# GNN layer plus top-2 MoE FFN in raw Bass: on-chip edge bucketing, indexed scatter and gather, and a five-engine pipeline over node pairs

A Trainium2 kernel in raw Bass, reviewed for correctness before it was run.

## The reference

~~~python
import numpy as np
import jax
import jax.numpy as jnp
def _softmax(x, axis=-1):
    return jax.nn.softmax(x, axis=axis)
def _gelu(x):
    return jax.nn.gelu(x, approximate=True)
def _silu(x):
    return jax.nn.silu(x)
def _sigmoid(x):
    return jax.nn.sigmoid(x)
def _layernorm(x, axis=-1, eps=1e-05):
    m = jnp.mean(x, axis=axis, keepdims=True)
    v = jnp.var(x, axis=axis, keepdims=True)
    return (x - m) / jnp.sqrt(v + eps)
def _scatter_add(tgt, idx, src, axis=0):
    return tgt.at[idx].add(src)
def _segment_sum(src, seg, n):
    return jax.ops.segment_sum(src, seg, n)
kernel_name = 'mk_gnn_ffn_d1_gnn_r8_d35bf4'
def setup_inputs(seed: int=0):
    np.random.seed(seed)
    _w = jnp.asarray
    def _rec_inputs():
        import jax
        import jax.numpy as jnp
        _gk = jax.random.key(seed)
        x = -0.0002117 + 1 * jax.random.normal(jax.random.fold_in(_gk, 1), (6250, 256), jnp.float32)
        src = jax.random.randint(jax.random.fold_in(_gk, 2), (100000,), 0, 6250, jnp.int32)
        dst = jax.random.randint(jax.random.fold_in(_gk, 3), (100000,), 0, 6250, jnp.int32)
        _o = jnp.argsort(dst, stable=True)
        src = src[_o]
        dst = dst[_o]
        edge_weight = jax.random.uniform(jax.random.fold_in(_gk, 12), (100000,), jnp.float32, 0.0, 0.999999)
        return (x, src, dst, edge_weight)
    x, src, dst, edge_weight = _rec_inputs()
    def _L0_gnn_setup():
        import jax, jax.numpy as jnp
        import numpy as np
        N_NODES = 12500
        N_EDGES = 200000
        D = 256
        key = jax.random.key(seed)
        ks = jax.random.split(key, 8)
        h6_all = jax.random.normal(ks[0], (N_NODES, D), dtype=jnp.float32)
        edge_index = jax.random.randint(ks[1], (2, N_EDGES), 0, N_NODES, dtype=jnp.int64)
        edge_weight = jax.random.uniform(ks[2], (N_EDGES,), dtype=jnp.float32)
        s = 1.0 / np.sqrt(D)
        W = jax.random.normal(ks[3], (D, D), dtype=jnp.float32) * s
        b = jnp.zeros((D,), dtype=jnp.float32)
        W1 = jax.random.normal(ks[4], (D, D), dtype=jnp.float32) * s
        b1 = jnp.zeros((D,), dtype=jnp.float32)
        W2 = jax.random.normal(ks[5], (D, D), dtype=jnp.float32) * s
        b2 = jnp.zeros((D,), dtype=jnp.float32)
        return {'h6_all': h6_all, 'edge_index': edge_index, 'edge_weight': edge_weight, 'W': W, 'b': b, 'W1': W1, 'b1': b1, 'W2': W2, 'b2': b2}
    _L0_gnn_all = _L0_gnn_setup()
    _L0_gnn_in = {k: v for k, v in _L0_gnn_all.items() if k in ('W', 'b', 'W1', 'b1', 'W2', 'b2')}
    del _L0_gnn_all
    def _L0_ffn_setup():
        import jax, jax.numpy as jnp
        import numpy as np
        NUM_EXPERTS = 8
        TOP_K = 2
        B, S, D = (8, 1024, 256)
        def _moe(tokens, router_w, w1, b1, w2, b2):
            N = tokens.shape[0]
            E = router_w.shape[0]
            logits = tokens.astype(jnp.float32) @ router_w.astype(jnp.float32).T
            probs = jax.nn.softmax(logits, axis=-1)
            rw, re = jax.lax.top_k(probs, TOP_K)
            if TOP_K > 1:
                rw = rw / jnp.maximum(rw.sum(-1, keepdims=True), 1e-12)
            rw = rw.astype(tokens.dtype)
            combine = jnp.zeros((N, E), tokens.dtype).at[jnp.arange(N)[:, None], re].set(rw)
            out = tokens
            for e in range(E):
                h = jax.nn.gelu(tokens @ w1[e] + b1[e], approximate=False)
                y = h @ w2[e] + b2[e]
                out = out + combine[:, e:e + 1] * y
            return out
        key = jax.random.key(seed)
        ks = jax.random.split(key, 4)
        scale = 1.0 / np.sqrt(D).astype(np.float32)
        return {'input_embeddings': jax.random.normal(ks[0], (B, S, D), jnp.float32), 'router_w': jax.random.normal(ks[1], (NUM_EXPERTS, D), jnp.float32) * scale, 'w1': jax.random.normal(ks[2], (NUM_EXPERTS, D, D), jnp.float32) * scale, 'b1': jnp.zeros((NUM_EXPERTS, D), jnp.float32), 'w2': jax.random.normal(ks[3], (NUM_EXPERTS, D, D), jnp.float32) * scale, 'b2': jnp.zeros((NUM_EXPERTS, D), jnp.float32)}
    _L0_ffn_all = _L0_ffn_setup()
    _L0_ffn_in = {k: v for k, v in _L0_ffn_all.items() if k in ('router_w', 'w1', 'b1', 'w2', 'b2')}
    del _L0_ffn_all
    return {'x': x, 'src': src, 'dst': dst, 'edge_weight': edge_weight, 'L0_gnn_W': _L0_gnn_in['W'], 'L0_gnn_b': _L0_gnn_in['b'], 'L0_gnn_W1': _L0_gnn_in['W1'], 'L0_gnn_b1': _L0_gnn_in['b1'], 'L0_gnn_W2': _L0_gnn_in['W2'], 'L0_gnn_b2': _L0_gnn_in['b2'], 'L0_ffn_router_w': _L0_ffn_in['router_w'], 'L0_ffn_w1': _L0_ffn_in['w1'], 'L0_ffn_b1': _L0_ffn_in['b1'], 'L0_ffn_w2': _L0_ffn_in['w2'], 'L0_ffn_b2': _L0_ffn_in['b2']}
def reference(x, src, dst, edge_weight, L0_gnn_W, L0_gnn_b, L0_gnn_W1, L0_gnn_b1, L0_gnn_W2, L0_gnn_b2, L0_ffn_router_w, L0_ffn_w1, L0_ffn_b1, L0_ffn_w2, L0_ffn_b2):
    import jax
    import jax.numpy as jnp
    def _L0_gnn_ref(h6_all, edge_index, edge_weight, W, b, W1, b1, W2, b2):
        import jax, jax.numpy as jnp
        import numpy as np
        N_NODES = 12500
        N_EDGES = 200000
        D = 256
        N = h6_all.shape[0]
        row, col = (edge_index[0], edge_index[1])
        sl = jnp.arange(N, dtype=edge_index.dtype)
        row_sl = jnp.concatenate([row, sl])
        col_sl = jnp.concatenate([col, sl])
        ew_sl = jnp.concatenate([edge_weight, jnp.ones((N,), dtype=edge_weight.dtype)])
        deg = jax.ops.segment_sum(ew_sl, row_sl, num_segments=N)
        dinv = jnp.where(deg > 0, jax.lax.rsqrt(deg), 0.0)
        norm = dinv[row_sl] * ew_sl * dinv[col_sl]
        xw = h6_all @ W
        msgs = xw[col_sl] * norm[:, None]
        h7 = jax.ops.segment_sum(msgs, row_sl, num_segments=N) + b
        h = jax.nn.relu(h7 @ W1 + b1)
        out = h @ W2 + b2
        return out
    def _L0_ffn_ref(input_embeddings, router_w, w1, b1, w2, b2):
        import jax, jax.numpy as jnp
        import numpy as np
        NUM_EXPERTS = 8
        TOP_K = 2
        B, S, D = (8, 1024, 256)
        def _moe(tokens, router_w, w1, b1, w2, b2):
            N = tokens.shape[0]
            E = router_w.shape[0]
            logits = tokens.astype(jnp.float32) @ router_w.astype(jnp.float32).T
            probs = jax.nn.softmax(logits, axis=-1)
            rw, re = jax.lax.top_k(probs, TOP_K)
            if TOP_K > 1:
                rw = rw / jnp.maximum(rw.sum(-1, keepdims=True), 1e-12)
            rw = rw.astype(tokens.dtype)
            combine = jnp.zeros((N, E), tokens.dtype).at[jnp.arange(N)[:, None], re].set(rw)
            out = tokens
            for e in range(E):
                h = jax.nn.gelu(tokens @ w1[e] + b1[e], approximate=False)
                y = h @ w2[e] + b2[e]
                out = out + combine[:, e:e + 1] * y
            return out
        b, s, d = input_embeddings.shape
        tokens = input_embeddings.reshape(b * s, d)
        return _moe(tokens, router_w, w1, b1, w2, b2).reshape(b, s, d)
    edge_index = jnp.stack([src, dst])
    x = x + _L0_gnn_ref(_layernorm(x, axis=-1), edge_index, edge_weight, L0_gnn_W, L0_gnn_b, L0_gnn_W1, L0_gnn_b1, L0_gnn_W2, L0_gnn_b2)
    x = x + _L0_ffn_ref(_layernorm(x, axis=-1)[None], L0_ffn_router_w, L0_ffn_w1, L0_ffn_b1, L0_ffn_w2, L0_ffn_b2)[0]
    return x
_drawn_inputs = setup_inputs
def setup_inputs(seed=0):
    import zlib
    import numpy as np
    out = dict(_drawn_inputs(seed))
    spreads = {'L0_gnn_b': (0.0, 0.1),
     'L0_gnn_b1': (0.0, 0.1),
     'L0_gnn_b2': (0.0, 0.1),
     'L0_ffn_b1': (0.0, 0.33),
     'L0_ffn_b2': (0.0, 0.1)}
    factors = {}
    for name, (base, spread) in spreads.items():
        noise = np.random.default_rng([zlib.crc32(name.encode()), seed]).standard_normal(out[name].shape)
        drawn = base * np.exp(spread * noise) if base else spread * noise
        out[name] = jnp.asarray(drawn.astype(out[name].dtype))
    for name, factor in factors.items():
        out[name] = (out[name] * factor).astype(out[name].dtype)
    return out
~~~

## The kernel

A first version; none has passed the check yet.

The kernel buckets 100,000 edges by 125-node source tile. It counts them with one-hot matmuls, ranks them with prefix matmuls, scatters 12-byte records to DRAM, and reads these back as a tile-ordered table. Normalised features times W, scaled by the inverse root degree, go to a DRAM table. Rows of it are gathered through an eight-group ring and summed per tile by selector matmuls. The GNN MLP of one node pair is interleaved with the eight experts of the previous pair, using hand-counted semaphores on all engines.

~~~python
import concourse.bass as bass
from concourse import mybir
from contextlib import ExitStack
NODES, D, EDGES, EXPERTS = 6250, 256, 100000, 8
P = 128
KD = D // P
TILE = 125
TILES = NODES // TILE
PAIRS = TILES // 2
BLOCK = 8
COLS = -(-EDGES // (P * BLOCK)) * BLOCK
BLOCKS = COLS // BLOCK
FULL = EDGES // COLS
REST = EDGES - FULL * COLS
GROUP = 4
SHIFT = 9
RING = 8
GROUPS = -(-(COLS // GROUP + TILES) // RING) * RING
SLOT_TILES = GROUPS * GROUP
COUNT_COLS = 56
COUNT_STEPS = COLS // COUNT_COLS
EPS = 1e-5
def build(nc, x, src, dst, edge_weight, gnn_w, gnn_b, gnn_w1, gnn_b1, gnn_w2, gnn_b2,
          router_w, w1, b1, w2, b2, out):
    f32, bf16, i32, u32 = mybir.dt.float32, mybir.dt.bfloat16, mybir.dt.int32, mybir.dt.uint32
    ALU, ACT, AX = mybir.AluOpType, mybir.ActivationFunctionType, mybir.AxisListType
    ds = bass.ds
    assert GROUP * P == 1 << SHIFT and COLS % COUNT_COLS == 0 and BLOCKS % 2 == 0
    records = nc.dram_tensor("records", [P, SLOT_TILES * 3], f32, kind="Internal").ap()
    xw_table = nc.dram_tensor("xw_table", [NODES, D], f32, kind="Internal").ap()
    x_v = x.rearrange("(t p) d -> p t d", p=TILE)
    out_v = out.rearrange("(t p) d -> p t d", p=TILE)
    table_v = xw_table.rearrange("(t p) d -> p t d", p=TILE)
    record_rows = records.rearrange("p (t r) -> (p t) r", r=3)
    ctx = ExitStack()
    with ctx:
        def sb(name, shape, dt=f32):
            return ctx.enter_context(nc.sbuf_tensor(name, shape, dt))
        def sem(name):
            return ctx.enter_context(nc.semaphore(name))
        ident = sb("ident", [P, P])
        before = sb("before", [P, P], bf16)
        ones = sb("ones", [P, P], bf16)
        zeros = sb("zeros", [P, 2 * D], bf16)
        tile_ids = sb("tile_ids", [P, TILES])
        row_ids = sb("row_ids", [P, TILE])
        expert_ids = sb("expert_ids", [P, EXPERTS])
        rows = sb("rows", [P, RING * GROUP, D])
        spare = [rows[:, :, :].rearrange("p t d -> p (t d)"), 0]
        def early(n):
            spare[1] += n
            assert spare[1] <= RING * GROUP * D
            return spare[0][:, spare[1] - n:spare[1]]
        count_hot = early(COUNT_COLS * TILES).bitcast(bf16).rearrange("p (u c b) -> p u c b", u=2, b=TILES)
        hot_w = early(2 * BLOCK * TILES).rearrange("p (u c b) -> p u c b", u=2, b=TILES)
        row_hot = early(2 * BLOCK * TILE).rearrange("p (u c b) -> p u c b", u=2, b=TILE)
        ranks = early(BLOCK * TILES).rearrange("p (c b) -> p c b", b=TILES)
        picked = early(BLOCK * TILES).rearrange("p (c b) -> p c b", b=TILES)
        src_i = sb("src_i", [P, COLS], i32)
        dst_i = sb("dst_i", [P, COLS], i32)
        weight = sb("weight", [P, COLS])
        src_f = sb("src_f", [P, COLS])
        tile_f = sb("tile_f", [P, COLS])
        tile_i = src_i
        row_f = sb("row_f", [P, COLS])
        rec = sb("rec", [P, 2, BLOCK, 3])
        slot = sb("slot", [P, COLS], i32)
        hot = sb("hot", [P, 2, BLOCK + 1, TILES], bf16)
        slot_now = sb("slot_now", [P, 2, BLOCK], i32)
        index = sb("index", [P, RING, GROUP], i32)
        counts = sb("counts", [P, TILES])
        groups_i = sb("groups_i", [P, TILES], i32)
        groups_f = sb("groups_f", [P, TILES])
        cum = sb("cum", [P, TILES])
        first_f = sb("first_f", [P, TILES])
        end_i = sb("end_i", [P, TILES], i32)
        first_i = sb("first_i", [P, TILES], i32)
        total_i = sb("total_i", [P, 1], i32)
        start = sb("start", [P, TILES])
        pos_f = sb("pos_f", [P, BLOCK])
        pos_i = sb("pos_i", [P, BLOCK], i32)
        lane_i = sb("lane_i", [P, BLOCK], i32)
        at_i = sb("at_i", [P, BLOCK], i32)
        deg = sb("deg", [TILE, TILES])
        positive = sb("positive", [TILE, TILES])
        dinv = sb("dinv", [TILE, TILES])
        w_sb = sb("w_sb", [P, KD, D])
        w1_sb = sb("w1_sb", [P, KD, D])
        w2_sb = sb("w2_sb", [P, KD, D])
        router_sb = sb("router_sb", [P, KD, EXPERTS])
        ew1 = sb("ew1", [P, EXPERTS, KD, D])
        ew2 = sb("ew2", [P, EXPERTS, KD, D])
        eb1 = sb("eb1", [P, EXPERTS, KD])
        eb2 = sb("eb2", [EXPERTS, D])
        b_bc = sb("b_bc", [TILE, D])
        b1_col = sb("b1_col", [P, KD])
        b2_bc = sb("b2_bc", [TILE, D])
        x_in = sb("x_in", [TILE, 2, D])
        xn = sb("xn", [TILE, 2, D])
        xn_t = sb("xn_t", [P, KD, 2 * TILE])
        xw = sb("xw", [TILE, TILES, D])
        meta = sb("meta", [P, SLOT_TILES, 3])
        select = sb("select", [P, GROUP, TILE])
        h7 = sb("h7", [TILE, 2, D])
        h7_t = sb("h7_t", [P, KD, 2 * TILE])
        r1_t = sb("r1_t", [P, KD, 2 * TILE])
        x1 = sb("x1", [TILE, 2, D])
        stats = sb("stats", [TILE, 2, 6])
        moments = sb("moments", [TILE, 2, 2])
        rstd = sb("rstd", [TILE, 2])
        var = sb("var", [TILE, 2])
        root_t = sb("root_t", [TILE, TILES])
        tok = sb("tok", [TILE, 2, D])
        tok_new = sb("tok_new", [P, KD, 2 * TILE])
        tok_t = sb("tok_t", [P, KD, 2 * TILE])
        top = sb("top", [TILE, 2])
        shifted = sb("shifted", [TILE, 2, EXPERTS])
        expo = sb("expo", [TILE, 2, EXPERTS])
        esum = sb("esum", [TILE, 2])
        probs = sb("probs", [TILE, 2, EXPERTS])
        best = sb("best", [TILE, 2, 8])
        best_at = sb("best_at", [TILE, 2, 8], u32)
        best_f = sb("best_f", [TILE, 2, 8])
        two = sb("two", [TILE, 2])
        share = sb("share", [TILE, 2, 2])
        second = sb("second", [TILE, 2, EXPERTS])
        comb_new = sb("comb_new", [TILE, 2, EXPERTS])
        comb = sb("comb", [TILE, 2, EXPERTS])
        comb_t = sb("comb_t", [EXPERTS, 2 * TILE])
        hid = sb("hid", [P, 2, KD, 2 * TILE])
        acc = sb("acc", [TILE, 2, D])
        out_sb = sb("out_sb", [TILE, 2, D])
        def bank(name):
            return ctx.enter_context(nc.psum_tensor(name, [P, 512], f32))
        ps_sum, ps_tp, ps_m1, ps_o2 = bank("ps_sum"), bank("ps_tp"), bank("ps_m1"), bank("ps_o2")
        ps_g = [bank("ps_g0"), bank("ps_g1")]
        ps_y = [bank("ps_y0"), bank("ps_y1")]
        ps_count = ps_sum[:, 0:BLOCK * TILES]
        ps_rank = [ps_g[u][:, 0:(BLOCK + 1) * TILES].rearrange("p (c b) -> p c b", b=TILES) for u in range(2)]
        ps_deg = ps_y[0][0:TILE, 0:TILES]
        def halves(ps):
            return ps[:, 0:KD * 2 * TILE].rearrange("p (k n) -> p k n", k=KD)
        def nodes(ps):
            return ps[0:TILE, :].rearrange("p (s d) -> p s d", s=2)
        s_const = sem("s_const")
        s_pad = sem("s_pad")
        s_zero = sem("s_zero")
        s_fill = sem("s_fill")
        s_src, s_dst, s_wt = sem("s_src"), sem("s_dst"), sem("s_wt")
        s_weights = sem("s_weights")
        s_chain = sem("s_chain")
        s_settle, s_settle_pool = sem("s_settle"), sem("s_settle_pool")
        s_hotc = sem("s_hotc")
        s_counted = sem("s_counted")
        s_base = sem("s_base")
        s_hot = sem("s_hot")
        s_ranked = sem("s_ranked")
        s_degd = sem("s_degd")
        s_rchain = sem("s_rchain")
        s_slot = sem("s_slot")
        s_row = sem("s_row")
        s_now = sem("s_now")
        s_index = sem("s_index")
        s_scat = [sem(f"s_scat{u}") for u in range(2)]
        s_xin = sem("s_xin")
        s_xused = sem("s_xused")
        s_tchain = sem("s_tchain")
        s_xn = sem("s_xn")
        s_xnt = sem("s_xnt")
        s_xnts = sem("s_xnts")
        s_xwp = sem("s_xwp")
        s_xw = sem("s_xw")
        s_table = sem("s_table")
        s_meta = sem("s_meta")
        s_rows = [sem(f"s_rows{u}") for u in range(GROUP)]
        s_sel = sem("s_sel")
        s_used = sem("s_used")
        s_sum = sem("s_sum")
        s_h7 = sem("s_h7")
        s_h7t, s_h7ts = sem("s_h7t"), sem("s_h7ts")
        s_m1, s_r1 = sem("s_m1"), sem("s_r1")
        s_o2, s_x1 = sem("s_o2"), sem("s_x1")
        s_xp = sem("s_xp")
        s_achain = sem("s_achain")
        s_bchain = sem("s_bchain")
        s_tok, s_tokt, s_tokn, s_tokc = sem("s_tok"), sem("s_tokt"), sem("s_tokn"), sem("s_tokc")
        s_log, s_shift, s_exp = sem("s_log"), sem("s_shift"), sem("s_exp")
        s_comb, s_ct, s_cts, s_by, s_acc = sem("s_comb"), sem("s_ct"), sem("s_cts"), sem("s_by"), sem("s_acc")
        s_g, s_gelu = sem("s_g"), sem("s_gelu")
        s_y = sem("s_y")
        s_yused = sem("s_yused")
        s_out, s_store = sem("s_out"), sem("s_store")
        WEIGHT_LOADS = 12
        block = ctx.enter_context(nc.Block())
        @block.sync
        def _(sp):
            sp.wait_ge(s_pad, 3)
            lots = [(0, FULL // 16 * 16, COLS), (FULL // 16 * 16, FULL, COLS), (FULL, FULL + 1, REST)]
            for arr, tile, s in ((src, src_i, s_src), (edge_weight, weight, s_wt), (dst, dst_i, s_dst)):
                for lo, hi, n in lots:
                    sp.dma_start(tile[lo:hi, 0:n],
                                 arr[lo * COLS:(hi - 1) * COLS + n].rearrange("(p c) -> p c", c=n)).then_inc(s, 16)
            sp.wait_ge(s_zero, 1)
            sp.dma_start(records, meta[:, :, :].rearrange("p t r -> p (t r)")).then_inc(s_fill, 16)
            def load_x(pair, s):
                sp.dma_start(x_in[:, :, :], x_v[:, ds(pair * 2, 2), :]).then_inc(s, 16)
            sp.dma_start(w_sb[:, :, :], gnn_w.rearrange("(k p) d -> p k d", p=P)).then_inc(s_weights, 16)
            sp.dma_start(w1_sb[:, :, :], gnn_w1.rearrange("(k p) d -> p k d", p=P)).then_inc(s_weights, 16)
            sp.dma_start(w2_sb[:, :, :], gnn_w2.rearrange("(k p) d -> p k d", p=P)).then_inc(s_weights, 16)
            for k in range(KD):
                sp.dma_start(router_sb[:, k, :], router_w[:, k * P:(k + 1) * P].rearrange("e p -> p e"),
                             allow_slow_non_contiguous=True).then_inc(s_weights, 16)
            sp.dma_start(ew1[:, :, :, :], w1.rearrange("e (k p) d -> p e k d", p=P)).then_inc(s_weights, 16)
            sp.dma_start(ew2[:, :, :, :], w2.rearrange("e (k p) d -> p e k d", p=P)).then_inc(s_weights, 16)
            sp.dma_start(eb2[:, :], b2).then_inc(s_weights, 16)
            sp.dma_start(b_bc[:, :], gnn_b.partition_broadcast(TILE)).then_inc(s_weights, 16)
            sp.dma_start(b2_bc[:, :], gnn_b2.partition_broadcast(TILE)).then_inc(s_weights, 16)
            with nc.allow_non_contiguous_dma(reason="bias columns"):
                sp.dma_start(b1_col[:, :], gnn_b1.rearrange("(k p) -> p k", p=P)).then_inc(s_weights, 16)
                sp.dma_start(eb1[:, :, :], b1.rearrange("e (k p) -> p e k", p=P)).then_inc(s_weights, 16)
            with sp.Fori(0, PAIRS) as i:
                sp.wait_ge(s_xused, i)
                load_x(i, s_xin)
                sp.wait_ge(s_xw, i * 2 + 2)
                sp.dma_start(table_v[:, ds(i * 2, 2), :], xw[:, ds(i * 2, 2), :]).then_inc(s_table, 16)
            for u in range(2):
                sp.wait_ge(s_scat[u], 16 * COLS // 2)
            sp.dma_start(meta[:, :, :].rearrange("p t r -> p (t r)"), records).then_inc(s_meta, 16)
            def store(pair):
                sp.dma_start(out_v[:, ds(pair * 2, 2), :], out_sb[:, :, :]).then_inc(s_store, 16)
            sp.wait_ge(s_xused, PAIRS)
            load_x(0, s_xp)
            with sp.Fori(1, PAIRS) as q:
                sp.wait_ge(s_x1, q)
                load_x(q, s_xp)
                sp.wait_ge(s_out, q)
                store(q - 1)
            sp.wait_ge(s_out, PAIRS)
            store(PAIRS - 1)
            sp.wait_ge(s_store, 16 * PAIRS)
        @block.gpsimd
        def _(pool):
            pool.memset(meta[:, :, :], 0.0).then_inc(s_zero, 1)
            pool.iota(tile_ids[:, :], [[1, TILES]], base=0, channel_multiplier=0,
                      allow_small_or_imprecise_dtypes=True).then_inc(s_const, 1)
            pool.iota(row_ids[:, :], [[1, TILE]], base=0, channel_multiplier=0,
                      allow_small_or_imprecise_dtypes=True).then_inc(s_const, 1)
            pool.iota(expert_ids[:, :], [[1, EXPERTS]], base=0, channel_multiplier=0,
                      allow_small_or_imprecise_dtypes=True).then_inc(s_const, 1)
            pool.memset(ident[:, :], 0.0).then_inc(s_const, 1)
            pool.memset(before[:, :], 1.0).then_inc(s_const, 1)
            pool.memset(ones[:, :], 1.0).then_inc(s_const, 1)
            pool.memset(zeros[:, :], 0.0).then_inc(s_const, 1)
            pool.memset(hot[:, :, :, :], 0.0).then_inc(s_const, 1)
            pool.wait_ge(s_const, 8)
            pool.affine_select(out=ident[:, :], in_=ident[:, :], compare_op=ALU.not_equal, fill=1.0,
                               base=0, pattern=[[-1, P]], channel_multiplier=1).then_inc(s_const, 1)
            pool.affine_select(out=before[:, :], in_=before[:, :], compare_op=ALU.is_gt, fill=0.0,
                               base=0, pattern=[[1, P]], channel_multiplier=-1).then_inc(s_const, 1)
            pool.wait_ge(s_fill, 16)
            with pool.Fori(0, BLOCKS // 2) as i:
                for u in range(2):
                    k = i * 2 + u
                    pool.wait_ge(s_now, k * 4 + 4)
                    pool.sem_inc(s_settle_pool, 1)
                    for c in range(BLOCK):
                        pool.indirect_dma_start(
                            out=record_rows,
                            in_=rec[:, u, c, :],
                            out_offset=bass.IndirectOffsetOnAxis(ap=slot_now[:, u, c:c + 1], axis=0),
                            in_offset=None).then_inc(s_scat[u], 16)
            pool.wait_ge(s_base, 1)
            total = pool.value_load(total_i[0:1, 0:1], min_val=1, max_val=GROUPS // RING)
            pool.wait_ge(s_meta, 16)
            pool.wait_ge(s_table, 16 * PAIRS)
            with pool.Fori(0, total) as i:
                for v in range(RING):
                    k = i * RING + v
                    pool.wait_ge(s_used, k * GROUP + GROUP)
                    pool.tensor_copy(index[:, v, :], meta[:, ds(k * GROUP, GROUP), 0].bitcast(i32)).then_inc(s_index, 1)
                    pool.wait_ge(s_index, k + 1)
                    for u in range(GROUP):
                        pool.wait_ge(s_rows[u], k * 16)
                        pool.sem_inc(s_settle_pool, 1)
                        pool.indirect_dma_start(
                            out=rows[:, v * GROUP + u, :], out_offset=None, in_=xw_table,
                            in_offset=bass.IndirectOffsetOnAxis(ap=index[:, v, u:u + 1], axis=0)).then_inc(s_rows[u], 16)
        @block.vector
        def _(dve):
            class Chain:
                def __init__(self, s, base=0):
                    self.s, self.base, self.n = s, base, 0
                def settle(self):
                    dve.sem_inc(s_settle, 1)
                def link(self, ins):
                    self.n += 1
                    ins.then_inc(self.s, 1)
                    dve.wait_ge(self.s, self.base + self.n)
            V = nc.vector
            ch = Chain(s_chain)
            lo_p = FULL // 32 * 32
            V.memset(src_i[lo_p:P, REST:COLS], NODES - 1).then_inc(s_pad, 1)
            V.memset(dst_i[lo_p:P, REST:COLS], 0).then_inc(s_pad, 1)
            V.memset(weight[lo_p:P, REST:COLS], 0.0).then_inc(s_pad, 1)
            dve.wait_ge(s_src, 48)
            ch.link(V.tensor_copy(src_f[:, :], src_i[:, :]))
            ch.link(V.tensor_scalar(tile_i[:, :], src_f[:, :], 1.0 / TILE, 0.001, ALU.mult, ALU.add))
            ch.link(V.tensor_copy(tile_f[:, :], tile_i[:, :]))
            ch.link(V.scalar_tensor_tensor(out=row_f[:, :], in0=tile_f[:, :], scalar=-float(TILE), in1=src_f[:, :],
                                           op0=ALU.mult, op1=ALU.add))
            ch.link(V.tensor_scalar(src_f[:, :], row_f[:, :], 0.0, None, ALU.is_lt))
            ch.link(V.tensor_tensor(tile_f[:, :], tile_f[:, :], src_f[:, :], ALU.subtract))
            ch.link(V.scalar_tensor_tensor(out=row_f[:, :], in0=src_f[:, :], scalar=float(TILE), in1=row_f[:, :],
                                           op0=ALU.mult, op1=ALU.add))
            dve.sem_inc(s_row, 1)
            dve.wait_ge(s_const, 10)
            with dve.Fori(0, COUNT_STEPS // 2) as i:
                for u in range(2):
                    dve.wait_ge(s_counted, i * 2 + u + 1)
                    V.tensor_tensor(
                        count_hot[:, u, :, :],
                        tile_f[:, ds(i * (2 * COUNT_COLS) + u * COUNT_COLS, COUNT_COLS)].unsqueeze(2).to_broadcast([P, COUNT_COLS, TILES]),
                        tile_ids[:, :].unsqueeze(1).to_broadcast([P, COUNT_COLS, TILES]), ALU.is_equal).then_inc(s_hotc, 1)
            dve.wait_ge(s_counted, COUNT_STEPS + 3)
            ch.link(V.tensor_reduce(counts[:, :], ps_count.rearrange("p (c b) -> p b c", b=TILES), AX.X, ALU.add))
            ch.link(V.tensor_scalar(groups_i[:, :], counts[:, :], float((1 << SHIFT) - 1), None, ALU.add))
            ch.link(V.tensor_scalar(groups_i[:, :], groups_i[:, :], SHIFT, None, ALU.arith_shift_right))
            ch.link(V.tensor_scalar(groups_i[:, :], groups_i[:, :], 1, None, ALU.max))
            ch.link(V.tensor_copy(groups_f[:, :], groups_i[:, :]))
            ch.link(V.memset(start[:, :], 1.0))
            ch.link(V.tensor_tensor_scan(cum[:, :], start[:, :], groups_f[:, :], 0.0, ALU.mult, ALU.add))
            ch.link(V.tensor_tensor(first_f[:, :], cum[:, :], groups_f[:, :], ALU.subtract))
            ch.link(V.tensor_scalar(total_i[:, :], cum[:, TILES - 1:TILES], float(RING - 1), None, ALU.add))
            ch.link(V.tensor_scalar(total_i[:, :], total_i[:, :], RING.bit_length() - 1, None, ALU.arith_shift_right))
            ch.link(V.tensor_copy(end_i[:, :], cum[:, :]))
            ch.link(V.tensor_copy(first_i[:, :], first_f[:, :]))
            dve.sem_inc(s_base, 1)
            ch.link(V.tensor_scalar(start[:, :], first_f[:, :], float(1 << SHIFT), None, ALU.mult))
            dve.wait_ge(s_wt, 48)
            PER_BLOCK = 8
            with dve.Fori(0, BLOCKS // 2) as i:
                for u in range(2):
                    k = i * 2 + u
                    rc = Chain(s_rchain, k * PER_BLOCK)
                    cols = ds(i * (2 * BLOCK) + u * BLOCK, BLOCK)
                    tiles_at = tile_f[:, cols].unsqueeze(2).to_broadcast([P, BLOCK, TILES])
                    ids = tile_ids[:, :].unsqueeze(1).to_broadcast([P, BLOCK, TILES])
                    dve.wait_ge(s_degd, k + 1)
                    rc.link(V.tensor_tensor(hot[:, u, 0:BLOCK, :], tiles_at, ids, ALU.is_equal))
                    V.tensor_tensor(hot_w[:, u, :, :], hot[:, u, 0:BLOCK, :],
                                    weight[:, cols].unsqueeze(2).to_broadcast([P, BLOCK, TILES]), ALU.mult).then_inc(s_hot, 1)
                    V.tensor_tensor(row_hot[:, u, :, :], row_f[:, cols].unsqueeze(2).to_broadcast([P, BLOCK, TILE]),
                                    row_ids[:, :].unsqueeze(1).to_broadcast([P, BLOCK, TILE]), ALU.is_equal).then_inc(s_hot, 1)
                    dve.wait_ge(s_ranked, k + 1)
                    rc.link(V.tensor_tensor(ranks[:, :, :], ps_rank[u][:, 0:BLOCK, :],
                                            start[:, :].unsqueeze(1).to_broadcast([P, BLOCK, TILES]), ALU.add))
                    rc.link(V.tensor_tensor(start[:, :], start[:, :], ps_rank[u][:, BLOCK, :], ALU.add))
                    rc.link(V.tensor_tensor(picked[:, :, :], ranks[:, :, :], hot[:, u, 0:BLOCK, :], ALU.mult))
                    rc.link(V.tensor_reduce(pos_f[:, :], picked[:, :, :], AX.X, ALU.add))
                    rc.link(V.tensor_copy(pos_i[:, :], pos_f[:, :]))
                    rc.link(V.tensor_scalar(lane_i[:, :], pos_i[:, :], P - 1, None, ALU.bitwise_and))
                    rc.link(V.tensor_scalar(at_i[:, :], pos_i[:, :], 7, None, ALU.arith_shift_right))
                    V.scalar_tensor_tensor(out=slot[:, cols], in0=lane_i[:, :], scalar=float(SLOT_TILES), in1=at_i[:, :],
                                           op0=ALU.mult, op1=ALU.add).then_inc(s_slot, 1)
                    assert rc.n == PER_BLOCK
            def inverse_root(chain, y, v, t):
                chain.link(V.tensor_scalar(t.bitcast(i32), v.bitcast(i32), 1, None, ALU.arith_shift_right))
                chain.link(V.tensor_scalar(y.bitcast(i32), t.bitcast(i32), -1.0, float(0x5f3759df), ALU.mult, ALU.add))
                for _ in range(3):
                    chain.link(V.scalar_tensor_tensor(out=t, in0=y, scalar=-0.5, in1=v, op0=ALU.mult, op1=ALU.mult))
                    chain.link(V.tensor_tensor(t, t, y, ALU.mult))
                    chain.link(V.scalar_tensor_tensor(out=y, in0=t, scalar=1.5, in1=y, op0=ALU.add, op1=ALU.mult))
            dve.wait_ge(s_degd, BLOCKS + 3)
            ch.link(V.tensor_scalar(deg[:, :], ps_deg, 1.0, None, ALU.add))
            ch.link(V.tensor_scalar(positive[:, :], deg[:, :], 0.0, None, ALU.is_gt))
            ch.link(V.tensor_scalar(deg[:, :], deg[:, :], 1e-30, None, ALU.max))
            inverse_root(ch, dinv[:, :], deg[:, :], root_t[:, :])
            ch.link(V.tensor_tensor(dinv[:, :], dinv[:, :], positive[:, :], ALU.mult))
            def layer_norm(chain, of, to, last):
                for s in range(2):
                    chain.link(V.bn_stats(stats[:, s, :], of[:, s, :]))
                chain.settle()
                for s in range(2):
                    if s:
                        chain.settle()
                    chain.link(V.bn_aggr(moments[:, s, :], stats[:, s, :]))
                chain.link(V.tensor_scalar(var[:, :], moments[:, :, 1], EPS, None, ALU.add))
                inverse_root(chain, rstd[:, :], var[:, :], root_t[:, 0:2])
                for s in range(2):
                    last(V.tensor_scalar(to[:, s, :], of[:, s, :], moments[:, s, 0:1], rstd[:, s:s + 1],
                                         ALU.subtract, ALU.mult))
            with dve.Fori(0, PAIRS) as i:
                tc = Chain(s_tchain, i * 16)
                dve.wait_ge(s_xin, i * 16 + 16)
                dve.wait_ge(s_xnt, i)
                layer_norm(tc, x_in, xn, lambda ins: ins.then_inc(s_xn, 1))
                dve.wait_ge(s_xn, i * 2 + 2)
                dve.sem_inc(s_xused, 1)
                dve.wait_ge(s_xnt, i + 1)
                V.tensor_copy(xn_t[:, :, :], halves(ps_tp)).then_inc(s_xnts, 1)
                dve.wait_ge(s_xwp, i + 1)
                for s in range(2):
                    V.tensor_scalar(xw[:, ds(i * 2 + s, 1), :].rearrange("p t d -> p (t d)"), nodes(ps_o2)[:, s, :],
                                    dinv[:, ds(i * 2 + s, 1)], None, ALU.mult).then_inc(s_xw, 1)
            dve.wait_ge(s_meta, 16)
            dve.sem_inc(s_yused, 1)
            def selectors(tile):
                begin = dve.value_load(first_i[0:1, ds(tile, 1)], min_val=0, max_val=GROUPS - 1)
                end = dve.value_load(end_i[0:1, ds(tile, 1)], min_val=1, max_val=GROUPS)
                with dve.Fori(begin, end) as k:
                    for u in range(GROUP):
                        dve.wait_ge(s_used, k * GROUP + u + 1 + (RING - 1) * GROUP)
                        V.tensor_scalar(select[:, u, :], row_ids[:, :],
                                        meta[:, ds(k * GROUP + u, 1), 1:2].rearrange("p t r -> p (t r)"), meta[:, ds(k * GROUP + u, 1), 2:3].rearrange("p t r -> p (t r)"),
                                        ALU.is_equal, ALU.mult).then_inc(s_sel, 1)
            def both(v, n):
                return v.unsqueeze(2).to_broadcast([TILE, 2, n])
            def body(pair, first, last):
                prev = pair - 1
                A = Chain(s_achain, pair * A_LINKS)
                def add_expert(e):
                    if first:
                        return
                    dve.wait_ge(s_y, prev * EXPERTS + e + 2)
                    if e == EXPERTS - 1:
                        dve.wait_ge(s_store, prev * 16)
                    for s in range(2):
                        ins = V.scalar_tensor_tensor(
                            out=(out_sb if e == EXPERTS - 1 else acc)[:, s, :], in0=nodes(ps_y[e % 2])[:, s, :],
                            scalar=comb[:, s, e:e + 1], in1=acc[:, s, :], op0=ALU.mult, op1=ALU.add)
                        ins.then_inc(s_bchain, 1)
                    dve.wait_ge(s_bchain, prev * 2 * EXPERTS + 2 * e + 2)
                    dve.sem_inc(s_yused, 1)
                if not last:
                    for s in range(2):
                        selectors(pair * 2 + s)
                    dve.wait_ge(s_sum, pair * 2 + 2)
                    for s in range(2):
                        V.scalar_tensor_tensor(out=h7[:, s, :], in0=nodes(ps_sum)[:, s, :], scalar=dinv[:, ds(pair * 2 + s, 1)],
                                               in1=b_bc[:, :], op0=ALU.mult, op1=ALU.add).then_inc(s_h7, 1)
                add_expert(0)
                add_expert(1)
                if not last:
                    dve.wait_ge(s_o2, pair + 1)
                    dve.wait_ge(s_xp, pair * 16 + 16)
                    A.link(V.tensor_tensor(x1[:, :, :], nodes(ps_o2), x_in[:, :, :], ALU.add))
                    dve.sem_inc(s_x1, 1)
                    A.link(V.tensor_tensor(x1[:, :, :], x1[:, :, :], b2_bc[:, :].unsqueeze(1).to_broadcast([TILE, 2, D]), ALU.add))
                    layer_norm(A, x1, tok, lambda ins: ins.then_inc(s_tok, 1))
                add_expert(2)
                add_expert(3)
                add_expert(4)
                if not last:
                    logits = ps_o2[0:TILE, 0:2 * EXPERTS].rearrange("p (s e) -> p s e", e=EXPERTS)
                    dve.wait_ge(s_log, pair + 1)
                    A.link(V.tensor_reduce(top[:, :], logits, AX.X, ALU.max))
                    V.tensor_tensor(shifted[:, :, :], logits, both(top[:, :], EXPERTS), ALU.subtract).then_inc(s_shift, 1)
                add_expert(5)
                if not last:
                    dve.wait_ge(s_exp, pair + 1)
                    A.link(V.tensor_reduce(esum[:, :], expo[:, :, :], AX.X, ALU.add))
                    A.link(V.reciprocal(esum[:, :], esum[:, :]))
                    A.link(V.tensor_tensor(probs[:, :, :], expo[:, :, :], both(esum[:, :], EXPERTS), ALU.mult))
                    for s in range(2):
                        A.settle()
                        A.link(V.max(best[:, s, :], probs[:, s, :]))
                    for s in range(2):
                        A.settle()
                        A.link(V.max_index(best_at[:, s, :], best[:, s, :], probs[:, s, :]))
                    A.link(V.tensor_copy(best_f[:, :, :], best_at[:, :, :]))
                    A.link(V.tensor_tensor(two[:, :], best[:, :, 0], best[:, :, 1], ALU.add))
                    A.link(V.tensor_scalar(two[:, :], two[:, :], 1e-12, None, ALU.max))
                    A.link(V.reciprocal(two[:, :], two[:, :]))
                    A.link(V.tensor_tensor(share[:, :, :], best[:, :, 0:2], both(two[:, :], 2), ALU.mult))
                    for s in range(2):
                        A.link(V.tensor_scalar(second[:, s, :], expert_ids[0:TILE, :], best_f[:, s, 1:2], share[:, s, 1:2],
                                               ALU.is_equal, ALU.mult))
                    for s in range(2):
                        A.link(V.tensor_scalar(comb_new[:, s, :], expert_ids[0:TILE, :], best_f[:, s, 0:1], share[:, s, 0:1],
                                               ALU.is_equal, ALU.mult))
                    A.link(V.tensor_tensor(comb_new[:, :, :], comb_new[:, :, :], second[:, :, :], ALU.add))
                    dve.sem_inc(s_comb, 1)
                add_expert(6)
                add_expert(7)
                if not first:
                    dve.sem_inc(s_out, 1)
                if not last:
                    A.link(V.tensor_copy(comb[:, :, :], comb_new[:, :, :]))
                    dve.wait_ge(s_tok, pair * 2 + 2)
                    A.link(V.tensor_tensor(acc[:, :, :], x1[:, :, :], tok[:, :, :], ALU.add))
                    dve.wait_ge(s_by, pair + 1)
                    A.link(V.tensor_tensor(acc[:, :, :], nodes(ps_o2), acc[:, :, :], ALU.add))
                    dve.sem_inc(s_acc, 1)
                    assert A.n == A_LINKS, A.n
            A_LINKS = 39
            body(0, True, False)
            with dve.Fori(1, PAIRS) as pair:
                body(pair, False, False)
            body(PAIRS, False, True)
        @block.tensor
        def _(pe):
            T = nc.tensor
            pe.wait_ge(s_const, 10)
            T.matmul(ps_count, ones[:, :], zeros[:, 0:BLOCK * TILES], start=True, stop=False).then_inc(s_counted, 2)
            with pe.Fori(0, COUNT_STEPS // 2) as i:
                for u in range(2):
                    pe.wait_ge(s_hotc, i * 2 + u + 1)
                    for c in range(0, COUNT_COLS, BLOCK):
                        last = T.matmul(ps_count, ones[:, :], count_hot[:, u, c:c + BLOCK, :].rearrange("p c b -> p (c b)"), start=False, stop=False)
                    last.then_inc(s_counted, 1)
            T.matmul(ps_count, ones[:, :], zeros[:, 0:BLOCK * TILES], start=False, stop=True).then_inc(s_counted, 1)
            T.matmul(ps_deg, zeros[:, 0:TILE], zeros[:, 0:TILES], start=True, stop=False).then_inc(s_degd, 2)
            with pe.Fori(0, BLOCKS // 2) as i:
                for u in range(2):
                    k = i * 2 + u
                    pe.wait_ge(s_hot, k * 2 + 2)
                    T.matmul(ps_rank[u], before[:, :], hot[:, u, :, :], start=True, stop=False)
                    for c in range(BLOCK):
                        last = T.matmul(ps_rank[u][:, c + 1:BLOCK + 1, :], ones[:, :],
                                        hot[:, u, c:c + 1, :].to_broadcast([P, BLOCK - c, TILES]), start=False, stop=c == BLOCK - 1)
                    last.then_inc(s_ranked, 1)
                    for c in range(BLOCK):
                        last = T.matmul(ps_deg, row_hot[:, u, c, :], hot_w[:, u, c, :], start=False, stop=False)
                    last.then_inc(s_degd, 1)
            T.matmul(ps_deg, zeros[:, 0:TILE], zeros[:, 0:TILES], start=False, stop=True).then_inc(s_degd, 1)
            def transposes(of, s_of, base, per_tile=True):
                for s in range(2):
                    pe.wait_ge(s_of, base + s + 1)
                    for kd in range(KD):
                        last = T.transpose(halves(ps_tp)[:, kd, s * TILE:(s + 1) * TILE], of[:, s, kd * P:(kd + 1) * P],
                                           ident[0:TILE, 0:TILE])
                return last
            def by_nodes(ps, lhs, rhs):
                for s in range(2):
                    for kd in range(KD):
                        last = T.matmul(nodes(ps)[:, s, :], lhs[:, kd, s * TILE:(s + 1) * TILE], rhs[:, kd, :],
                                        start=kd == 0, stop=kd == KD - 1)
                return last
            def by_features(ps, lhs, rhs):
                for f in range(KD):
                    for kd in range(KD):
                        last = T.matmul(halves(ps)[:, f, :], lhs[:, kd, f * P:(f + 1) * P], rhs[:, kd, :],
                                        start=kd == 0, stop=kd == KD - 1)
                return last
            pe.wait_ge(s_weights, 16 * WEIGHT_LOADS)
            with pe.Fori(0, PAIRS) as i:
                pe.wait_ge(s_xnts, i)
                transposes(xn, s_xn, i * 2).then_inc(s_xnt, 1)
                pe.wait_ge(s_xnts, i + 1)
                pe.wait_ge(s_xw, i * 2)
                by_nodes(ps_o2, xn_t, w_sb).then_inc(s_xwp, 1)
            pe.wait_ge(s_xw, PAIRS * 2)
            pe.wait_ge(s_base, 1)
            pe.sem_inc(s_used, RING * GROUP)
            pe.sem_inc(s_y, 1)
            def tile_sum(pair, s):
                tile = pair * 2 + s
                begin = pe.value_load(first_i[0:1, ds(tile, 1)], min_val=0, max_val=GROUPS - 1)
                end = pe.value_load(end_i[0:1, ds(tile, 1)], min_val=1, max_val=GROUPS)
                total = nodes(ps_sum)[:, s, :]
                T.matmul(total, zeros[0:P, 0:TILE], zeros[:, 0:D], start=True, stop=False)
                with pe.Fori(begin, end) as k:
                    ring = (k % RING) * GROUP
                    for u in range(GROUP):
                        pe.wait_ge(s_rows[u], k * 16 + 16)
                        pe.wait_ge(s_sel, k * GROUP + u + 1)
                        T.matmul(total, select[:, u, :], rows[:, ds(ring + u, 1), :].rearrange("p c d -> p (c d)"),
                                 start=False, stop=False).then_inc(s_used, 1)
                T.matmul(total, ident[0:TILE, 0:TILE], xw[:, ds(tile, 1), :].rearrange("p c d -> p (c d)"),
                         start=False, stop=True).then_inc(s_sum, 1)
            def body(pair, first, last):
                prev = pair - 1
                def up(e):
                    if first:
                        return
                    if e == 0:
                        pe.wait_ge(s_tokc, prev + 1)
                    by_features(ps_g[e % 2], ew1[:, e, :, :], tok_t).then_inc(s_g, 1)
                def down(e):
                    if first:
                        return
                    pe.wait_ge(s_gelu, prev * 2 * EXPERTS + 2 * e + 2)
                    pe.wait_ge(s_yused, prev * EXPERTS + e)
                    by_nodes(ps_y[e % 2], hid[:, e % 2, :, :], ew2[:, e, :, :]).then_inc(s_y, 1)
                if not last:
                    pe.wait_ge(s_h7, pair * 2)
                    tile_sum(pair, 0)
                    tile_sum(pair, 1)
                up(0)
                up(1)
                if not last:
                    pe.wait_ge(s_tokc, pair)
                    transposes(h7, s_h7, pair * 2).then_inc(s_h7t, 1)
                down(0)
                if not last:
                    pe.wait_ge(s_h7ts, pair + 1)
                    pe.wait_ge(s_cts, pair)
                    by_features(ps_m1, w1_sb, h7_t).then_inc(s_m1, 1)
                up(2)
                down(1)
                if not last:
                    pe.wait_ge(s_r1, pair * 2 + 2)
                    pe.wait_ge(s_acc, pair)
                    by_nodes(ps_o2, r1_t, w2_sb).then_inc(s_o2, 1)
                up(3)
                down(2)
                up(4)
                down(3)
                if not last:
                    transposes(tok, s_tok, pair * 2).then_inc(s_tokt, 1)
                up(5)
                down(4)
                if not last:
                    pe.wait_ge(s_tokn, pair + 1)
                    pe.wait_ge(s_x1, pair + 1)
                    for s in range(2):
                        for kd in range(KD):
                            done = T.matmul(ps_o2[0:TILE, s * EXPERTS:(s + 1) * EXPERTS],
                                            tok_new[:, kd, s * TILE:(s + 1) * TILE], router_sb[:, kd, :],
                                            start=kd == 0, stop=kd == KD - 1)
                    done.then_inc(s_log, 1)
                up(6)
                down(5)
                up(7)
                if not last:
                    pe.wait_ge(s_comb, pair + 1)
                    for s in range(2):
                        done = T.transpose(ps_m1[0:EXPERTS, s * TILE:(s + 1) * TILE], comb_new[:, s, :], ident[0:TILE, 0:TILE])
                    done.then_inc(s_ct, 1)
                down(6)
                if not last:
                    pe.wait_ge(s_cts, pair + 1)
                    for s in range(2):
                        done = T.matmul(nodes(ps_o2)[:, s, :], comb_t[:, s * TILE:(s + 1) * TILE], eb2[:, :], start=True, stop=True)
                    done.then_inc(s_by, 1)
                down(7)
            body(0, True, False)
            with pe.Fori(1, PAIRS) as pair:
                body(pair, False, False)
            body(PAIRS, False, True)
        @block.scalar
        def _(act):
            S = nc.scalar
            act.wait_ge(s_dst, 48)
            act.wait_ge(s_wt, 48)
            act.wait_ge(s_row, 1)
            with act.Fori(0, BLOCKS // 2) as i:
                for u in range(2):
                    cols = ds(i * (2 * BLOCK) + u * BLOCK, BLOCK)
                    act.wait_ge(s_scat[u], i * (16 * BLOCK))
                    S.activation(rec[:, u, :, 0].bitcast(i32), dst_i[:, cols], ACT.Copy).then_inc(s_now, 1)
                    S.activation(rec[:, u, :, 1], row_f[:, cols], ACT.Copy).then_inc(s_now, 1)
                    S.activation(rec[:, u, :, 2], weight[:, cols], ACT.Copy).then_inc(s_now, 1)
                    act.wait_ge(s_slot, i * 2 + u + 1)
                    S.activation(slot_now[:, u, :], slot[:, cols], ACT.Copy).then_inc(s_now, 1)
            act.wait_ge(s_weights, 16 * WEIGHT_LOADS)
            def body(pair, first, last):
                prev = pair - 1
                def gelu(e):
                    if first:
                        return
                    act.wait_ge(s_g, prev * EXPERTS + e + 1)
                    act.wait_ge(s_y, prev * EXPERTS + e)
                    for f in range(KD):
                        S.activation(hid[:, e % 2, f, :], halves(ps_g[e % 2])[:, f, :], ACT.Gelu,
                                     bias=eb1[:, e, f:f + 1]).then_inc(s_gelu, 1)
                gelu(0)
                gelu(1)
                if not last:
                    act.wait_ge(s_h7t, pair + 1)
                    act.wait_ge(s_m1, pair)
                    S.activation(h7_t[:, :, :], halves(ps_tp), ACT.Copy).then_inc(s_h7ts, 1)
                    act.wait_ge(s_m1, pair + 1)
                    act.wait_ge(s_o2, pair)
                    for f in range(KD):
                        S.activation(r1_t[:, f, :], halves(ps_m1)[:, f, :], ACT.Relu, bias=b1_col[:, f:f + 1]).then_inc(s_r1, 1)
                gelu(2)
                gelu(3)
                gelu(4)
                if not last:
                    act.wait_ge(s_tokt, pair + 1)
                    act.wait_ge(s_log, pair)
                    S.activation(tok_new[:, :, :], halves(ps_tp), ACT.Copy).then_inc(s_tokn, 1)
                gelu(5)
                if not last:
                    act.wait_ge(s_shift, pair + 1)
                    act.wait_ge(s_comb, pair)
                    S.activation(expo[:, :, :], shifted[:, :, :], ACT.Exp).then_inc(s_exp, 1)
                gelu(6)
                gelu(7)
                if not last:
                    act.wait_ge(s_ct, pair + 1)
                    act.wait_ge(s_by, pair)
                    S.activation(comb_t[:, :], ps_m1[0:EXPERTS, 0:2 * TILE], ACT.Copy).then_inc(s_cts, 1)
                    act.wait_ge(s_g, pair * EXPERTS)
                    S.activation(tok_t[:, :, :], halves(ps_tp), ACT.Copy).then_inc(s_tokc, 1)
            body(0, True, False)
            with act.Fori(1, PAIRS) as pair:
                body(pair, False, False)
            body(PAIRS, False, True)
_INS = ['x', 'src', 'dst', 'edge_weight', 'L0_gnn_W', 'L0_gnn_b', 'L0_gnn_W1', 'L0_gnn_b1', 'L0_gnn_W2', 'L0_gnn_b2',
        'L0_ffn_router_w', 'L0_ffn_w1', 'L0_ffn_b1', 'L0_ffn_w2', 'L0_ffn_b2']
_OUTS = [((6250, 256), 'float32')]
def kernel(**inputs):
    import numpy as _np
    import concourse.bacc as _bacc
    from concourse import mybir as _mybir
    from concourse.bass_utils import run_bass_kernel_spmd as _run
    nc = _bacc.Bacc("TRN2", target_bir_lowering=False, num_devices=1)
    arrays, args = {}, []
    for name in _INS:
        a = _np.ascontiguousarray(inputs[name])
        arrays[f"in_{name}_dram"] = a
        args.append(nc.dram_tensor(f"in_{name}_dram", a.shape, _mybir.dt.from_np(a.dtype), kind="ExternalInput").ap())
    for i, (shape, dtype) in enumerate(_OUTS):
        dt = _mybir.dt.from_np(_np.dtype(dtype))
        args.append(nc.dram_tensor(f"out_{i}_dram", shape, dt, kind="ExternalOutput").ap())
    build(nc, *args)
    r = _run(nc, [arrays], core_ids=[0])
    return r.results[0]["out_0_dram"]
~~~

## The check

The check is the build for the chip, then a run in the instruction-level simulator with its race detector on. The run must end, and the outputs must be finite and agree with the reference within bounds. The ways it can end:

A. it passes
B. a data race: two accesses to the same memory (SBUF, PSUM or DRAM) that nothing orders, a PSUM bank conflict among them
C. a semaphore race: a wait that different increments can meet, or an increment or clear that is not ordered with a wait and can change what the wait sees
D. deadlock or hang: instructions wait on each other for ever, whether the build finds the cycle, the simulator stops, or the run times out
E. NaN or inf turns up in an output or on the way
F. wrong values: finite, but they differ from the reference by more than the check allows
G. a read of memory that was never written or still holds another tile's data, or an access out of bounds
H. the build refuses the kernel: no space, an operand or instruction that the hardware rules do not allow, or a check of the builder such as low-precision accumulation
I. the chip stops the program with an error

## The review, before the run

**Constants.** COLS=784, BLOCKS=98, FULL=127, REST=432, GROUPS=248, SLOT_TILES=992. Padding adds 352 zero-weight edges on node 6249. The total is then 100,352 = 196·512, so the groups number at most 246, and `total_i` is at most 31.

**Space.** The SBUF tensors sum to about 199.5 KB per partition, against about 208 KiB usable (the Trainium skill, "SBUF — State Buffer"). The `early` views use 6400 of 8192 words of `rows`. All eight PSUM banks are used, and no output exceeds 512 columns.

**Counting and ranking.**
- `s_counted` goes 2, then one per step, then one: 17 = `COUNT_STEPS + 3`. Step k waits for k+1, so its half of `count_hot` was consumed at step k-2.
- `s_degd` ends at 101 = `BLOCKS + 3`, and the same argument covers `hot`, `hot_w` and `row_hot`.
- `PER_BLOCK` counts eight links. The ninth column of `hot` is zeroed by the pool, so column 8 of `ps_rank` holds the block totals.
- Slots are unique and below 2^24, so fp32 integer arithmetic is exact. The tile/row split survives either rounding mode because a negative row is corrected.

**Scatter.**
- ACT waits `s_scat[u] >= i*128`, exactly what has been issued on that semaphore, before it reuses `rec` and `slot_now`.
- SP waits 6272 on each of the two, the full total. `s_fill` orders the zero fill before the first scatter.
- Up to sixteen scatters are in flight into `records`. Their rows are disjoint, so this is safe if the detector uses actual addresses.

**Ring.**
- `s_used` starts at 32. The pool's wait 4k+4 means group k-8 has been consumed. Rounded-up groups need at most cum-1 finished groups, so they do not hang, and they gather row 0.
- `select[u]` waits for 4k+u+29, meaning matmul (k-1,u) is done.
- Each `s_rows[u]` has one DMA in flight. `index[:, v]` is rewritten only after its old gather has landed.
- The `early` views die before the first gather: the pool waits on `s_table`, behind `s_xw`, behind the DVE's wait for 101.

**Expert pipeline, with n = prev·8+e.**
- `s_y` starts at 1. DVE waits n+2, meaning down n is done. ACT waits n, meaning down n-2 has released `hid`.
- `s_yused` starts at 1. PE waits n, meaning expert n-2 has been read out of `ps_y`.
- Each `up(e)` from e=2 on follows `down(e-2)`, which waited for the gelu that read that `ps_g` bank.
- Walking one body across PE, ACT, DVE and SP finds no cycle. `A_LINKS` counts to 39, and `layer_norm` gives 16 links, matching `i * 16`.

**PSUM reuse.**
- `ps_tp` is guarded by `s_h7ts` and `s_tokc`.
- `ps_m1` is guarded by `s_r1` and `s_cts`.
- `ps_o2` is guarded by `s_xw` in the first loop, then by `s_acc`, `s_x1` and the `s_comb`→`s_cts` chain.
- `ps_sum` is guarded by `s_h7`.
- Groups sharing a bank run one after another, so a start flag clears no open partial sum.

**Other buffers.** `x_in` is guarded by `s_xused` and `s_x1`, and `out_sb` by `s_store`. Every `sem_inc` that publishes data follows a completion wait. Twelve weight loads match `WEIGHT_LOADS`.

**Numerics.** All feature matmuls are fp32, and bf16 carries only zeros and ones. Three Newton steps from the bit-trick seed reach fp32 accuracy. Self loop, both residuals and the combined expert bias match the reference. Partial tiles and padding are initialised, so no NaN source is visible.

**Least trust.** The select build takes both pointer scalars at register offsets: `meta[:, ds(k * GROUP + u, 1), 1:2]`, with `dinv[:, ds(...)]` similar. A builder could refuse that, or `then_inc(s_counted, 2)` on a matmul. Next come the overlapping scatters, should the detector treat `record_rows` as one region. The columns of `ps_rank` that the last matmul does not write matter less on the chip, since the skill page "PSUM — Partial Sum Buffer" says the last flag has no observable effect.

Chances: A 47, B 13, C 5, D 6, E 1, F 6, G 4, H 16, I 2.

Forecast: A

## The result

The version passed the check.

## Why

Case A means that the build, the run with its race detector, and the comparison all went through. No earlier try and no run with a part left out is shown. The mechanisms below are read from the code, and every broken variant named is not run.

**Gather ring.**
- PE seeds the ring with `pe.sem_inc(s_used, RING * GROUP)`, which is 32, and each selector matmul adds one.
- The pool's `pool.wait_ge(s_used, k * GROUP + GROUP)` therefore needs 4(k-7) matmuls. Groups 0 to k-8 are then consumed, which frees the `rows` and `index` slots of group k.
- The DVE's wait for 4k+u+29 needs 4k+u-3 matmuls, so matmul (k-1,u) has released `select[:, u, :]`.
- A seed of 36 would let `rows` and `select` be overwritten one step early.
- With a seed of 28, the DVE would stand before its first select waiting for 29. PE would stand before its first selector matmul waiting for `s_sel` to reach 1. Neither could move.

**DMA semaphores.** Where a DMA semaphore paces the reuse of a buffer, its wait value is the whole amount issued so far.
- `act.wait_ge(s_scat[u], i * (16 * BLOCK))` covers eight scatters per earlier trip, and the next eight need ACT's later `s_now` increments.
- `pool.wait_ge(s_rows[u], k * 16)` leaves one gather in flight per semaphore.
- `s_table` may have several stores in flight, but its only wait is the final 16·25 = 400.
- A smaller wait on `s_scat` could be met by increments from different scatters while `rec` was still being read.

**Records.** Each tile starts at `first_f` times 512 and ranks count upwards, so all 100,352 slots are distinct. No slot value exceeds 126,975, so all are exact in fp32. The zero fill completes (`s_fill`) before the first scatter, so unused slots carry index 0 and weight 0. Without the fill, those slots would be reads of unwritten DRAM.

**Borrowed memory.** The `early` views take 6400 of the 8192 words in `rows`. Their last reader on PE is the degree matmul of the last block. The DVE waits for `BLOCKS + 3` = 101 on `s_degd` before `dinv`. `xw`, `s_table` and the first gather follow from there.

**Expert pipeline.** With n = prev·8+e, `s_y` and `s_yused` each start one ahead.
- The DVE's wait for n+2 means down n is done.
- ACT's wait for n means down n-2 has released `hid`.
- PE's wait for n means the DVE has read expert n-2 out of `ps_y`.

Without the seed on `s_y`, the DVE's wait at n would need down n+1. Already at expert 5 of the first pair that never comes: PE issues down 6 after its wait on `s_comb`, which the DVE raises after expert 5.

**Chains.** The links count to 16, 8 and 39, matching the bases `i * 16`, `k * PER_BLOCK` and `pair * A_LINKS`. One link too few would raise every later base above the true count, and the DVE would wait for ever. Asserts guard the 8 and the 39; the 16 in `i * 16` has no assert of its own, though the 39 includes the 16 links of `layer_norm`.

**Numerics.** Feature matmuls are fp32, and bf16 holds only zeros and ones. The tile/row split corrects a negative row, so either rounding on conversion gives the same result.

**Not settled.** The margin of the numerical match is not shown. Nothing waits on `s_settle` or `s_settle_pool`, so what those increments are needed for does not follow from this pass. Which single guard the detector would have missed was not tried.

## On a chip

A pass leaves open how the 12-byte scatters behave on silicon, since up to sixteen can be in flight into neighbouring DRAM rows: the Trainium skill, "DMA: Bandwidth & Descriptors", says that below 512 B the SDMA does a read-modify-write, and it does not say whether two such writes close together are safe. The real error of the `Gelu` and `Exp` tables and all timing are also open; nothing shown measures them for this kernel.

## The review in hindsight

The forecast was right. The deciding step was turning the seeded semaphores into matmul and expert numbers: "4k+4 means group k-8 has been consumed", "`select[u]` waits for 4k+u+29", and n+2, n and n for the expert pipeline. Together with the link counts of 16, 8 and 39, these closed the places where a hand-counted schedule usually slips.

The named doubts were fair to hold open. The build took the register-offset pointer scalars and the increment by two on a matmul, and the detector accepted the scatters in flight together. No rule in the material forbade the pointer scalars, so that doubt rested on unfamiliarity; the material does list compute semaphores as incrementing by 1, so the doubt about the increment by two had a line behind it, and the build took it all the same.

Among the small gaps are three. The review did not say why several `s_table` and `s_weights` transfers may share a semaphore; the answer is that their only waits ask for the full total. It named `s_h7ts` and `s_tokc` for `ps_tp` but left out `s_xnts`, which guards that bank in the first loop. It also passed over the `settle` increments without noting that nothing waits on them. None of these would have changed the letter.

## What to carry to other kernels

In a hand-synchronised ring, subtract the seed from each wait and name the exact instruction that must have finished; then check that this is the last user of the slot, and that rounded-up trips at the end can still be met. Where several DMAs share one semaphore, accept a wait that asks for everything that can have been issued on it by the time the wait passes, or keep one DMA in flight on it by waiting for the earlier ones before each next one is issued, because the engines of different transfers finish independently. Where links are counted into a loop base, count them by hand, and assert the count in the builder.
